# Overlapping the first own-weight product with the edge-count loop: PSUM placement, bank hand-over and order of the layer-0 products

A Trainium2 kernel in raw Bass, reviewed for correctness before it was run.

## The reference

~~~python
import numpy as np
import jax
import jax.numpy as jnp
def _softmax(x, axis=-1):
    return jax.nn.softmax(x, axis=axis)
def _gelu(x):
    return jax.nn.gelu(x, approximate=True)
def _silu(x):
    return jax.nn.silu(x)
def _sigmoid(x):
    return jax.nn.sigmoid(x)
def _layernorm(x, axis=-1, eps=1e-05):
    m = jnp.mean(x, axis=axis, keepdims=True)
    v = jnp.var(x, axis=axis, keepdims=True)
    return (x - m) / jnp.sqrt(v + eps)
def _scatter_add(tgt, idx, src, axis=0):
    return tgt.at[idx].add(src)
def _segment_sum(src, seg, n):
    return jax.ops.segment_sum(src, seg, n)
kernel_name = 'mk_gnn_ffn_d1_gnn_r16_9cabc9'
def setup_inputs(seed: int=0):
    np.random.seed(seed)
    _w = jnp.asarray
    def _rec_inputs():
        import jax
        import jax.numpy as jnp
        _gk = jax.random.key(seed)
        x = -0.0002117 + 1 * jax.random.normal(jax.random.fold_in(_gk, 1), (625, 1024), jnp.float32)
        _s = jax.random.randint(jax.random.fold_in(_gk, 2), (5000,), 0, 625, jnp.int32)
        _d = jax.random.randint(jax.random.fold_in(_gk, 3), (5000,), 0, 625, jnp.int32)
        _loop = jnp.arange(625, dtype=jnp.int32)
        src = jnp.concatenate([_s, _d, _loop])
        dst = jnp.concatenate([_d, _s, _loop])
        _o = jnp.argsort(dst, stable=True)
        src = src[_o]
        dst = dst[_o]
        return (x, src, dst)
    x, src, dst = _rec_inputs()
    def _L0_gnn_setup():
        import jax, jax.numpy as jnp
        import numpy as np
        N_NODES = 25000
        N_EDGES = 25000
        D = 1024
        def _sage_layer(h, edge_src, edge_dst, deg_inv, W_self, W_neigh, b):
            msg = h[edge_src]
            agg = jax.ops.segment_sum(msg, edge_dst, num_segments=h.shape[0])
            mean = agg * deg_inv[:, None]
            return h @ W_self + mean @ W_neigh + b
        key = jax.random.key(seed)
        ks = jax.random.split(key, 8)
        s = 1.0 / np.sqrt(D)
        return {'x': jax.random.normal(ks[0], (N_NODES, D), dtype=jnp.float32), 'edge_src': jax.random.randint(ks[1], (N_EDGES,), 0, N_NODES, dtype=jnp.int32), 'edge_dst': jax.random.randint(ks[2], (N_EDGES,), 0, N_NODES, dtype=jnp.int32), 'W_self0': jax.random.normal(ks[3], (D, D), dtype=jnp.float32) * s, 'W_neigh0': jax.random.normal(ks[4], (D, D), dtype=jnp.float32) * s, 'b0': jnp.zeros((D,), dtype=jnp.float32), 'W_self1': jax.random.normal(ks[5], (D, D), dtype=jnp.float32) * s, 'W_neigh1': jax.random.normal(ks[6], (D, D), dtype=jnp.float32) * s, 'b1': jnp.zeros((D,), dtype=jnp.float32)}
    _L0_gnn_all = _L0_gnn_setup()
    _L0_gnn_in = {k: v for k, v in _L0_gnn_all.items() if k in ('W_self0', 'W_neigh0', 'b0', 'W_self1', 'W_neigh1', 'b1')}
    del _L0_gnn_all
    def _L0_ffn_setup():
        import jax, jax.numpy as jnp
        import numpy as np
        HIDDEN_SIZE = 1024
        NUM_EXPERTS = 8
        MOE_INTERMEDIATE_SIZE = 1408
        NUM_EXPERTS_PER_TOK = 2
        SHARED_EXPERT_INTERMEDIATE_SIZE = 176
        B, T = (2, 1024)
        W_SCALE = 0.02
        key = jax.random.key(seed)
        ks = jax.random.split(key, 8)
        H, E, I, SI = (HIDDEN_SIZE, NUM_EXPERTS, MOE_INTERMEDIATE_SIZE, SHARED_EXPERT_INTERMEDIATE_SIZE)
        return {'x': jax.random.normal(ks[0], (B, T, H), jnp.float32), 'gate_w': jax.random.normal(ks[1], (E, H), jnp.float32) * W_SCALE, 'experts_gate_up': jax.random.normal(ks[2], (E, 2 * I, H), jnp.float32) * W_SCALE, 'experts_down': jax.random.normal(ks[3], (E, H, I), jnp.float32) * W_SCALE, 'shared_gate_w': jax.random.normal(ks[4], (SI, H), jnp.float32) * W_SCALE, 'shared_up_w': jax.random.normal(ks[5], (SI, H), jnp.float32) * W_SCALE, 'shared_down_w': jax.random.normal(ks[6], (H, SI), jnp.float32) * W_SCALE, 'shared_expert_gate_w': jax.random.normal(ks[7], (1, H), jnp.float32) * W_SCALE}
    _L0_ffn_all = _L0_ffn_setup()
    _L0_ffn_in = {k: v for k, v in _L0_ffn_all.items() if k in ('gate_w', 'experts_gate_up', 'experts_down', 'shared_gate_w', 'shared_up_w', 'shared_down_w', 'shared_expert_gate_w')}
    del _L0_ffn_all
    return {'x': x, 'src': src, 'dst': dst, 'L0_gnn_W_self0': _L0_gnn_in['W_self0'], 'L0_gnn_W_neigh0': _L0_gnn_in['W_neigh0'], 'L0_gnn_b0': _L0_gnn_in['b0'], 'L0_gnn_W_self1': _L0_gnn_in['W_self1'], 'L0_gnn_W_neigh1': _L0_gnn_in['W_neigh1'], 'L0_gnn_b1': _L0_gnn_in['b1'], 'L0_ffn_gate_w': _L0_ffn_in['gate_w'], 'L0_ffn_experts_gate_up': _L0_ffn_in['experts_gate_up'], 'L0_ffn_experts_down': _L0_ffn_in['experts_down'], 'L0_ffn_shared_gate_w': _L0_ffn_in['shared_gate_w'], 'L0_ffn_shared_up_w': _L0_ffn_in['shared_up_w'], 'L0_ffn_shared_down_w': _L0_ffn_in['shared_down_w'], 'L0_ffn_shared_expert_gate_w': _L0_ffn_in['shared_expert_gate_w']}
def reference(x, src, dst, L0_gnn_W_self0, L0_gnn_W_neigh0, L0_gnn_b0, L0_gnn_W_self1, L0_gnn_W_neigh1, L0_gnn_b1, L0_ffn_gate_w, L0_ffn_experts_gate_up, L0_ffn_experts_down, L0_ffn_shared_gate_w, L0_ffn_shared_up_w, L0_ffn_shared_down_w, L0_ffn_shared_expert_gate_w):
    import jax
    import jax.numpy as jnp
    def _L0_gnn_ref(x, edge_src, edge_dst, W_self0, W_neigh0, b0, W_self1, W_neigh1, b1):
        import jax, jax.numpy as jnp
        import numpy as np
        N_NODES = 25000
        N_EDGES = 25000
        D = 1024
        def _sage_layer(h, edge_src, edge_dst, deg_inv, W_self, W_neigh, b):
            msg = h[edge_src]
            agg = jax.ops.segment_sum(msg, edge_dst, num_segments=h.shape[0])
            mean = agg * deg_inv[:, None]
            return h @ W_self + mean @ W_neigh + b
        N = x.shape[0]
        deg = jax.ops.segment_sum(jnp.ones_like(edge_dst, dtype=x.dtype), edge_dst, num_segments=N)
        deg_inv = 1.0 / jnp.maximum(deg, 1.0)
        h = jax.nn.relu(_sage_layer(x, edge_src, edge_dst, deg_inv, W_self0, W_neigh0, b0))
        out = _sage_layer(h, edge_src, edge_dst, deg_inv, W_self1, W_neigh1, b1)
        return out
    def _L0_ffn_ref(x, gate_w, experts_gate_up, experts_down, shared_gate_w, shared_up_w, shared_down_w, shared_expert_gate_w):
        import jax, jax.numpy as jnp
        import numpy as np
        HIDDEN_SIZE = 1024
        NUM_EXPERTS = 8
        MOE_INTERMEDIATE_SIZE = 1408
        NUM_EXPERTS_PER_TOK = 2
        SHARED_EXPERT_INTERMEDIATE_SIZE = 176
        B, T = (2, 1024)
        W_SCALE = 0.02
        Bx, Tx, H = x.shape
        E = gate_w.shape[0]
        I = experts_down.shape[2]
        x_flat = x.reshape(Bx * Tx, H)
        logits = x_flat @ gate_w.T
        scores = jax.nn.softmax(logits, axis=-1)
        _, topk_ids = jax.lax.top_k(scores, NUM_EXPERTS_PER_TOK)
        in_topk = jax.nn.one_hot(topk_ids, E, dtype=x.dtype).sum(axis=1)
        w = scores * in_topk
        gu = jnp.einsum('nh,eih->nei', x_flat, experts_gate_up)
        g, u = (gu[..., :I], gu[..., I:])
        h = jax.nn.silu(g) * u
        expert_out = jnp.einsum('nei,ehi->neh', h, experts_down)
        out = jnp.einsum('neh,ne->nh', expert_out, w)
        shared = jax.nn.silu(x_flat @ shared_gate_w.T) * (x_flat @ shared_up_w.T) @ shared_down_w.T
        shared_weight = jax.nn.sigmoid(x_flat @ shared_expert_gate_w.T)
        out = out + shared_weight * shared
        return out.reshape(Bx, Tx, H)
    x = x + _L0_gnn_ref(_layernorm(x, axis=-1), src, dst, L0_gnn_W_self0, L0_gnn_W_neigh0, L0_gnn_b0, L0_gnn_W_self1, L0_gnn_W_neigh1, L0_gnn_b1)
    x = x + _L0_ffn_ref(_layernorm(x, axis=-1)[None], L0_ffn_gate_w, L0_ffn_experts_gate_up, L0_ffn_experts_down, L0_ffn_shared_gate_w, L0_ffn_shared_up_w, L0_ffn_shared_down_w, L0_ffn_shared_expert_gate_w)[0]
    return x
_drawn_inputs = setup_inputs
def setup_inputs(seed=0):
    import zlib
    import numpy as np
    out = dict(_drawn_inputs(seed))
    spreads = {'L0_gnn_b0': (0.0, 0.1), 'L0_gnn_b1': (0.0, 0.1)}
    factors = {'L0_ffn_shared_expert_gate_w': 22.479}
    for name, (base, spread) in spreads.items():
        noise = np.random.default_rng([zlib.crc32(name.encode()), seed]).standard_normal(out[name].shape)
        drawn = base * np.exp(spread * noise) if base else spread * noise
        out[name] = jnp.asarray(drawn.astype(out[name].dtype))
    for name, factor in factors.items():
        out[name] = (out[name] * factor).astype(out[name].dtype)
    return out
~~~

## The kernel before

This version passed the check below.

Parts that the change does not touch are left out, as marked.

~~~python
import numpy as np
import concourse.bass as bass
from concourse import mybir
from contextlib import ExitStack, contextmanager
F32 = mybir.dt.float32
F32R = mybir.dt.float32r
F16 = mybir.dt.float16
I32 = mybir.dt.int32
ALU = mybir.AluOpType
ACT = mybir.ActivationFunctionType
AX = mybir.AxisListType
N = 625
TP = 125
NT = 5
D = 1024
KC = 8
NE = 8
NEDGE = 10625
EC = NEDGE // TP
GE = 5
NG = EC // GE
RING = 15
HW = 314
IC = 11
NB = 5
YROWS = 2 * N + NB * 128
UNIT = 2048
NRAW = 4
NHL = 2
SW = 362
EPS = 1e-5
# ... lines 32 to 36 left out
class Engine:
# ... lines 38 to 44 left out
    def wait(self, *tokens):
        for sem, n in tokens:
            if n > self.seen.get(id(sem), 0):
                self.seen[id(sem)] = n
                self.ops.append(lambda e, s=sem, v=n: e.wait_ge(s, v))
    def run(self, fn):
        self.ops.append(fn)
    def do(self, fn, counter=None):
        c = counter or self.main
        c.n += c.step
        self.ops.append(lambda e, s=c.sem, k=c.step: fn(e).then_inc(s, k))
        return (c.sem, c.n)
    def then(self, fn):
# ... lines 58 to 82 left out
def build(nc, x, src, dst, b0, b1, wn0, ws0, wn1, ws1, sgu, sd, wgu, wd, out):
    ctx = ExitStack()
    with ctx:
        def sem(name):
            return ctx.enter_context(nc.semaphore(name))
        def sb(name, shape, dt):
            return ctx.enter_context(nc.sbuf_tensor(name, shape, dt))
# ... lines 90 to 197 left out
        sl = [at(f"sl{i}", [128, 128], F32, 134144 + 512 * i) for i in range(NB)]
        he = [at(f"he{i}", [128, 128], F32, (105472 + 512 * i) if i < 4 else 136704) for i in range(NB)]
        Pl = at("Pl", [128, NT, 640], F16, 107520)
        gtl = at("gtl", [128, NT, NE, NE], F32, 107520)
        wh.append(at("wh2", [128, UNIT], F32R, 117760))
        wl.append(at("wl2", [128, UNIT], F32R, 125952))
        wh.append(at("wh3", [128, UNIT], F32R, R1 + 8192))
        wl.append(at("wl3", [128, UNIT], F32R, R1 + 28672))
        acc = at("acc", [128, NT, D], F32, R1)
        ylo = at("ylo", [128, NT, D], F32, R1 + 20480)
        yhi = [at("yhi0", [128, NT, 512], F32, 97280), at("yhi1", [128, NT, 512], F32, R2)]
        at("end", [128, 8], F32, RX + 9216)
        ps = ctx.enter_context(nc.psum_tensor("ps", [128, 4096], F32))
        def bank(k):
            return ps[:, 512 * k:512 * k + 512]
        x2d = nc.dram_tensor("x2d", [N, D], F32, kind="Internal").ap()
        yd = nc.dram_tensor("yd", [YROWS, D], F32, kind="Internal").ap()
        yd_half = yd.rearrange("r (h c) -> (r h) c", h=2)
        accd = nc.dram_tensor("accd", [N, D], F32, kind="Internal").ap()
# ... lines 217 to 219 left out
        def registers(eng, into, ap, top=None):
            eng.run(lambda e: into.extend(nc.values_load_multi_w_load_instructions(
                ap, engines=[eng.kind], min_val=0 if top else None, max_val=top, bass_reorder=False)[1]))
        def dma_counter(name):
            return Counter(sem(name), 16)
# ... lines 225 to 230 left out
        for w in (wn0, ws0, wn1, ws1):
            for q in range(4):
                units.append((w[q // 2, q % 2] if len(w.shape) == 4 else w[q], 128, UNIT))
        units += [(sgu[0], 128, 4 * SW), (sgu[1], 128, 4 * SW), (sd, 128, UNIT)]
        U_SH = 16
        U_FF = 19
# ... lines 237 to 241 left out
        raw_dma = [dma_counter(f"s_raw{i}") for i in range(NRAW)]
        loaded, conv_hi, conv_lo, unit_done = {}, {}, {}, {}
        next_conv = [0]
        t_accd, last_z2 = [], []
        def slot(u):
            if u == U_FF - 1:
                return 3
            return u % 2 if u < U_FF else (u - U_FF) % 3
        def lay_there(u):
            if u == U_FF - 1:
# ... lines 252 to 254 left out
            if u < U_FF + 2:
                last = u - 2 if u < U_FF else u - 3
            else:
                last = u - 3
            return [unit_done[last]] if last >= 0 else []
        def load(u):
            ap, p, n = units[u]
            if u >= NRAW:
                sp.wait(conv_hi[u - NRAW], conv_lo[u - NRAW])
            loaded[u] = sp.do(lambda e: e.dma_start(raw[u % NRAW][0:p, 0:n], ap), raw_dma[u % NRAW])
        def convert(u, rest=None):
            rest = rest or dve
            if u >= len(units):
# ... lines 268 to 271 left out
            _, p, n = units[u]
            r, h, l = raw[u % NRAW], wh[slot(u)], wl[slot(u)]
            act.wait(loaded[u])
            act.wait(*lay_there(u))
            rest.wait(*lay_there(u))
            conv_hi[u] = act.do(lambda e: e.activation(h[0:p, 0:n], r[0:p, 0:n], ACT.Copy))
            rest.wait(loaded[u], conv_hi[u])
            conv_lo[u] = rest.do(lambda e: e.tensor_tensor(l[0:p, 0:n], r[0:p, 0:n], h[0:p, 0:n].bitcast(F32),
                                                          ALU.subtract))
        next_load = [0]
        def load_ahead(u):
            while next_load[0] <= min(u + NRAW - 1, len(units) - 1):
                if next_load[0] >= NRAW and next_load[0] - NRAW not in conv_lo:
                    break
                load(next_load[0])
# ... lines 287 to 296 left out
        pool.do(lambda e: e.memset(tri[:, :], 1.0))
        pool.do(lambda e: e.memset(zero16[:, :], 0.0))
        pool.do(lambda e: e.memset(before[:, :, :], 1.0))
        pool.do(lambda e: e.iota(tokid[:, :], [[TP, NT]], base=0, channel_multiplier=1,
                                 allow_small_or_imprecise_dtypes=True))
        t_mem = pool.do(lambda e: e.iota(iota[:, :], [[1, 642]], base=0, channel_multiplier=0,
                                         allow_small_or_imprecise_dtypes=True))
        pool.wait(t_mem)
        pool.do(lambda e: e.affine_select(out=ident[:, :], in_=ident[:, :], compare_op=ALU.not_equal, fill=1.0,
# ... lines 306 to 317 left out
        def layer_norm_deviation(j):
            dve.wait(dve.main.now())
            dve.then(lambda e: e.bn_aggr(mv[0:TP, j, :], st[0:TP, j, :, :]))
            t = dve.do(lambda e: e.tensor_scalar(sd_[0:TP, j:j + 1], mv[0:TP, j, 1:2], EPS, None, ALU.add))
            act.wait(t)
            t = act.do(lambda e: e.activation(sd_[0:TP, j:j + 1], sd_[0:TP, j:j + 1], ACT.Sqrt))
# ... lines 324 to 329 left out
        free = {k: () for k in range(8)}
        def split_from_psum(hi_ap, lo_ap, p_ap, ready, banks):
            act.wait(ready)
            th = act.do(lambda e: e.activation(hi_ap, p_ap, ACT.Copy))
            dve.wait(ready, th)
            tl = dve.do(lambda e: e.tensor_tensor(lo_ap, p_ap, hi_ap.bitcast(F32), ALU.subtract))
            for k in banks:
                free[k] = (th, tl)
            return th, tl
        def turn(src_ap, j, hT, lT, banks=(6, 7)):
            for q, k in enumerate(banks):
                pe.wait(*free[k])
                pe.wait(t_const)
                def mm(e, q=q, k=k):
                    for i in range(4):
                        r = e.transpose(bank(k)[:, TP * i:TP * i + TP], src_ap[:, 128 * (4 * q + i):128 * (4 * q + i) + 128],
                                        ident[0:TP, 0:TP])
                    return r
                t = pe.do(mm)
                o = (slice(None), slice(4 * q, 4 * q + 4), slice(TP * j, TP * j + TP))
                last = split_from_psum(hT[o], lT[o], bank(k)[:, 0:500].rearrange("p (a b) -> p a b", a=4), t, [k])
            return last
        load_ahead(0)
        pool.do(lambda e: e.iota(thr[:, :], [[128, 4]], base=128, channel_multiplier=0,
                                 allow_small_or_imprecise_dtypes=True))
        for t in onehot:
            t_pad = pool.do(lambda e, t=t: e.memset(t[:, :, 0, 626:HW * 2], 1.0))
        t_pad = pool.do(lambda e: e.memset(hTh[:, :, 625:640].bitcast(F32), 0.0))
        t_pad = pool.do(lambda e: e.memset(hTl[:, :, 625:640].bitcast(F32), 0.0))
        t_norm = {}
        for j in range(NT + 2):
# ... lines 361 to 363 left out
            if j >= 2:
                pe.wait(t_norm[j - 2])
                t_hT = turn(h1[0:TP, j - 2, :], j - 2, hTh, hTl, (2 * j % 8, 2 * j % 8 + 1))
            if j < NT:
                t_norm[j] = layer_norm_apply(h1[0:TP, j, :], x1[0:TP, j, :], j, t_dev)
            if j == NT:
                convert(0)
        convert(1, pool)
        dve.wait(t_edges, t_const, t_pad)
        dve.do(lambda e: e.tensor_copy(srcf[0:TP, :], srci[0:TP, :]))
# ... lines 374 to 379 left out
        def ends_to_tiles():
# ... lines 381 to 387 left out
            dve.then(lambda e: e.tensor_tensor(over[0:NG], ends[0:NG, :].unsqueeze(2).to_broadcast([NG, 2, 4]),
                                               thr[0:NG, :].unsqueeze(1).to_broadcast([NG, 2, 4]), ALU.is_ge))
            t_tiles.append(dve.do(lambda e: e.tensor_reduce(tiles[0:NG, :], over[0:NG], AX.X, ALU.add)))
        def tiles_to_row():
            def row_of_tiles(e):
# ... lines 393 to 395 left out
            dve.wait(pe.do(row_of_tiles))
            t_win.append(dve.do(lambda e: e.tensor_copy(win[:, :], bank(5)[0:1, 256:256 + 2 * NG])))
            free[5] = tuple(t_win)
        oh_t, oh_read, by_scalar = {}, {}, []
        def on_scalar(c):
            return c >= RING and (c % GE == 1 or (c % GE == 3 and c // GE % 2 == 0))
        def one_hots(cs):
            for c in cs:
                hot, src_ap, dst_ap = ohs[c % RING][0:TP, 0:626], srcf[0:TP, c:c + 1], dstf[0:TP, c:c + 1]
                if c >= RING:
                    dve.wait(oh_read[(c - RING) // GE])
                if on_scalar(c):
                    act.wait(oh_read[(c - RING) // GE], t_nsrc)
                    a = away[len(by_scalar) % 2][0:TP, 0:626]
                    act.wait(*by_scalar[-2:-1])
                    act.then(lambda e, c=c, a=a: e.activation(a, iota[0:TP, 0:626], ACT.Abs, bias=nsrcf[0:TP, c:c + 1]))
                    t = act.do(lambda e, hot=hot, a=a: e.activation(hot, a, ACT.Relu, bias=ones[0:TP, 0:1], scale=-1.0))
                    by_scalar.append(t)
                else:
                    t = dve.do(lambda e, hot=hot, src_ap=src_ap: e.tensor_scalar(hot, iota[0:TP, 0:626], src_ap, None,
                                                                                 ALU.is_equal))
                oh_t[c] = (t, dve.do(lambda e, c=c, dst_ap=dst_ap: e.tensor_scalar(
                    ohd[c % RING][0:TP, :], iota[0:TP, 0:640], dst_ap, None, ALU.is_equal)))
        def tokens_by_weights(u0, hT, lT, ready, evac):
            pe.wait(*ready)
            for half in range(2):
                for kq in range(2):
                    u = u0 + 2 * half + kq
                    pe.wait(conv_hi[u], conv_lo[u])
                    for j in range(NT):
                        if kq == 0:
                            pe.wait(*free[j])
                        def mm(e, half=half, kq=kq, j=j, u=u):
                            for i in range(4):
                                k = 4 * kq + i
                                a, b = hT[:, k, TP * j:TP * j + TP], lT[:, k, TP * j:TP * j + TP]
                                wv, wlv = (w[slot(u)][:, 512 * i:512 * i + 512] for w in (wh, wl))
                                first = k == 0
                                e.matmul(bank(j)[0:TP, :], a, wlv, start=first, stop=False)
                                e.matmul(bank(j)[0:TP, :], a, wv, start=False, stop=False)
                                r = e.matmul(bank(j)[0:TP, :], b, wv, start=False, stop=(k == KC - 1))
                            return r
                        t = pe.do(mm)
                        if kq == 1:
                            evac(half, j, t)
                    unit_done[u] = t
                    if u < 2:
                        (ends_to_tiles, tiles_to_row)[u]()
                    convert(u + 2)
                    if u < 4:
                        one_hots(range(RING * u // 4, RING * (u + 1) // 4))
        z_t = []
        def evac_z(half, j, t):
            z_t.extend(split_from_psum(zh[0:TP, 4 * half:4 * half + 4, j, :], zl[0:TP, 4 * half:4 * half + 4, j, :],
                                       bank(j)[0:TP, :].rearrange("p (a b) -> p a b", a=4), t, [j]))
        pe.wait(t_pad)
        tokens_by_weights(0, hTh, hTl, t_hT, evac_z)
        pool.wait(pool.do(lambda e: e.memset(xres[:, 0, :], 0.0)), unit_done[0])
        for i in range(10):
            t_zero = pool.do(lambda e, i=i: e.dma_start(yd[128 * i:128 * i + 128, :], xres[:, 0, :]), s_z)
        pe.wait(*t_win)
        lowest_highest = []
        for n in range(2):
            registers(pe, lowest_highest, win[:, NG * n:NG * n + NG])
        for k in range(8):
            pe.wait(*free[k])
        def zero_banks(e):
            for k in range(7):
                r = e.matmul(bank(k), zero16[:, :], iota[:, 0:512], start=True, stop=False, skip_group_check=True)
            return r
        pe.do(zero_banks)
        def count(e, g, t):
            a0, a1 = 640 * t, 640 * t + 2 * HW
            for c in range(GE * g, GE * g + GE):
                a = a0
                while a < a1:
                    z = min(a1, (a // 512 + 1) * 512)
                    e.matmul(ps[:, a:z], ohd[c % RING][0:TP, 128 * t:128 * t + 128], ohs[c % RING][0:TP, a - a0:z - a0],
                             start=False, stop=False, skip_group_check=True)
                    a = z
        for g in range(NG):
            one_hots(range(max(RING, GE * g), max(RING, GE * g + GE)))
            for c in range(GE * g, GE * g + GE):
                pe.wait(*oh_t[c])
            for t in range(NT):
                with pe.branch(lambda g=g, t=t: lowest_highest[g] < t + 1):
                    with pe.branch(lambda g=g, t=t: lowest_highest[NG + g] > t - 1):
                        pe.run(lambda e, g=g, t=t: count(e, g, t))
            oh_read[g] = pe.do(lambda e: e.matmul(bank(7)[:, 0:128], zero16[:, :], iota[:, 0:128], start=True, stop=True))
        def close_banks(e):
            for k in range(7):
                r = e.matmul(bank(k), zero16[:, :], iota[:, 0:512], start=False, stop=True, skip_group_check=True)
            return r
        dve.wait(pe.do(close_banks), t_zero)
        counts = ps[:, 0:640 * NT].rearrange("p (t s) -> p t s", t=NT)
        dve.then(lambda e: e.tensor_scalar(deg[:, :].unsqueeze(2), counts[:, :, 626:627], 1.0, None, ALU.max))
        t_deg = dve.main.now()
        act.wait(t_deg)
        an_t = [act.do(lambda e, t=t: e.activation(an[:, t, 0:626], counts[:, t, 0:626], ACT.Copy)) for t in range(NT)]
        for k, t in enumerate((0, 1, 2, 3, 3, 4, 4, 4)):
            free[k] = (an_t[t],)
        dve.then(lambda e: e.reciprocal(dinv[:, :], deg[:, :]))
        for t in range(NT):
            t_diag = dve.do(lambda e, t=t: e.tensor_scalar(diag[:, t, :], ident[:, :], dinv[:, t:t + 1], None, ALU.mult))
        t_degmax = dve.do(lambda e: e.tensor_reduce(degmax[:, :], deg[:, :], AX.X, ALU.max))
        big = []
        def products(first, low, last):
            pe.run(first)
            with pe.branch(lambda: big[0] > 256):
                pe.run(low)
            return pe.do(last)
        r_done, w_done = {}, {}
        dve.wait(t_small)
        act.wait(t_small)
        def own(o):
            u = 4 + o // 2
            ka = 4 * (o % 2)
            pe.wait(conv_hi[u], conv_lo[u], *free[ka], *free[ka + 1])
            def mm(e):
                for k in range(KC):
                    w0 = 1024 * (o % 2) + 128 * k
                    wv, wlv = (w[slot(u)][:, w0:w0 + 128] for w in (wh, wl))
                    for lhs, rhs in ((wv, hTh), (wv, hTl), (wlv, hTh)):
                        for q in range(2):
                            r = e.matmul(bank(ka + q)[:, 0:HW], lhs, rhs[:, k, HW * q:HW * q + HW],
                                         start=(k == 0 and lhs is wv and rhs is hTh),
                                         stop=(k == KC - 1 and lhs is wlv))
                return r
            t = pe.do(mm)
            if o % 2 == 1:
                unit_done[u] = t
                convert(u + 2)
        def others(o):
            ka = 4 * (o % 2)
            kn = ka + 2
            pe.wait(*free[kn], *free[kn + 1])
            def part(z, a, start, stop):
                def mm(e):
                    for s in range(NT):
                        for q in range(2):
                            r = e.matmul(bank(kn + q)[:, 0:HW], z[0:TP, o, s, :], a[0:TP, s, HW * q:HW * q + HW],
                                         start=(start and s == 0), stop=(stop and s == NT - 1))
                    return r
                return mm
            t = products(part(zh, ath, True, False), part(zh, atl, False, False), part(zl, ath, False, True))
            def in_two(ap):
                return ap[:, 0:2 * HW].rearrange("p (q n) -> p q n", q=2)
            def banks(k):
                return ps[:, 512 * k:512 * k + 1024].rearrange("p (q n) -> p q n", q=2)[:, :, 0:HW]
            r = r32[o % 2]
            if o >= 2:
                dve.wait(*r_done[o - 2])
            dve.wait(t, *t_dinvB)
            dve.then(lambda e: e.tensor_tensor(in_two(r), banks(kn), in_two(dinvB), ALU.mult))
            dve.then(lambda e: e.tensor_tensor(in_two(r), banks(ka), in_two(r), ALU.add))
            t = dve.main.now()
            for k in range(ka, ka + 4):
                free[k] = (t,)
            act.wait(t)
            th = act.do(lambda e: e.activation(yTh[:, o, 0:2 * HW], r[:, 0:2 * HW], ACT.Relu, bias=b0t[:, o:o + 1]))
            dve.wait(th)
            dve.then(lambda e: e.tensor_scalar(r[:, 0:2 * HW], r[:, 0:2 * HW], b0t[:, o:o + 1], 0.0, ALU.add, ALU.max))
            tl = dve.do(lambda e: e.tensor_tensor(yTl[:, o, 0:2 * HW], r[:, 0:2 * HW], yTh[:, o, 0:2 * HW].bitcast(F32),
                                                  ALU.subtract))
            r_done[o] = (th, tl)
        own(0)
        pe.wait(*an_t, t_diag, t_degmax)
        at_t, t_dinvB = [], []
        def turn_counts(s, k):
            pe.wait(*free[k], *free[k + 1])
            def mm(e):
                for t in range(NT):
                    r = e.transpose(ps[0:TP, 512 * k + 128 * t:512 * k + 128 * t + 128], an[:, t, TP * s:TP * s + TP],
                                    ident[:, :])
                return r
            t = pe.do(mm)
            at_t.extend(split_from_psum(ath[0:TP, s, :], atl[0:TP, s, :], ps[0:TP, 512 * k:512 * k + 640], t, [k, k + 1]))
            return t
        def spread_degrees(k):
            pe.wait(*free[k], *free[k + 1])
            def mm(e):
                for t in range(NT):
                    e.matmul(ps[:, 512 * k + 128 * t:512 * k + 128 * t + 128], ones[:, :], diag[:, t, :], start=True,
                             stop=True)
                return e.transpose(ps[0:1, 512 * k + 768:512 * k + 896], degmax[:, :], ident[:, :])
            t = pe.do(mm)
            act.wait(t)
            tb = act.do(lambda e: e.activation(dinvB[:, :], ps[:, 512 * k:512 * k + 640], ACT.Copy))
            dve.wait(t, tb)
            dve.do(lambda e: e.tensor_reduce(degmax[0:1, :], ps[0:1, 512 * k + 768:512 * k + 896], AX.X, ALU.max))
            dve.wait(dve.main.now())
            t = dve.do(lambda e: e.tensor_copy(degtop[:, :], degmax[0:1, :]))
            free[k] = free[k + 1] = (tb, t)
            t_dinvB.extend((tb, t))
        turn_counts(0, 4)
        turn_counts(1, 6)
        spread_degrees(2)
        turn_counts(2, 4)
        turn_counts(3, 6)
        t_an = turn_counts(4, 2)
        act.wait(t_an)
        t_xr = act.do(lambda e: e.dma_start(xres[0:TP, :, :], x_t), dma_counter("s_xr"))
        own(1)
        pe.wait(*at_t, *z_t, *t_dinvB)
        registers(pe, big, degtop[:, :])
        others(0)
        others(1)
        for o in range(2, KC):
            own(o)
            others(o)
        t_yT = [t for o in range(KC) for t in r_done[o]]
        z2_t = []
        def evac_z2(half, j, t):
            c = slice(512 * half, 512 * half + 512)
            z2_t.extend(split_from_psum(z2h[0:TP, j, c], z2l[0:TP, j, c], bank(j)[0:TP, :], t, [j]))
        act.wait(*t_yT)
        t_b1 = act.do(lambda e: e.dma_start(b1t[:, :], b1), dma_counter("s_b1"))
        pe.wait(*free[7])
        def token_degrees(e):
            for j in range(NT):
                r = e.matmul(bank(7)[0:TP, j:j + 1], dinvB[0:1, TP * j:TP * j + TP], ones[0:1, 0:1], start=True, stop=True)
            return r
        dve.wait(pe.do(token_degrees))
        t_dinvT = dve.do(lambda e: e.tensor_copy(dinvT[0:TP, :], bank(7)[0:TP, 0:NT]))
        free[7] = (t_dinvT,)
        dve.wait(t_xr, t_b1)
        for j in range(NT):
            t_xr = dve.do(lambda e, j=j: e.tensor_tensor(xres[0:TP, j, :], xres[0:TP, j, :], b1t[0:TP, :], ALU.add))
        tokens_by_weights(8, yTh, yTl, t_yT, evac_z2)
        res_t = {}
        def evac_self(half, j, t):
            c = slice(512 * half, 512 * half + 512)
            dve.wait(t, t_xr)
            t = dve.do(lambda e: e.tensor_tensor(xres[0:TP, j, c], bank(j)[0:TP, :], xres[0:TP, j, c], ALU.add))
            free[j] = (t,)
            res_t[half, j] = t
        tokens_by_weights(12, yTh, yTl, t_yT, evac_self)
        s_x2 = [dma_counter("s_x20"), dma_counter("s_x21")]
        x2_sent, x2_turned, x2T_t = {}, {}, {}
        pe.wait(*z2_t)
        def neighbours(j, half):
            k = half
            pe.wait(*free[k])
            c = slice(512 * half, 512 * half + 512)
            def part(a, z, start, stop):
                def mm(e):
                    for s in range(NT):
                        r = e.matmul(bank(k)[0:TP, :], a[0:TP, s, TP * j:TP * j + TP], z[0:TP, s, c],
                                     start=(start and s == 0), stop=(stop and s == NT - 1))
                    return r
                return mm
            t = products(part(ath, z2h, True, False), part(atl, z2h, False, False), part(ath, z2l, False, True))
            dve.wait(t, res_t[half, j], t_dinvT)
            t = dve.do(lambda e: e.scalar_tensor_tensor(out=xres[0:TP, j, c], in0=bank(k)[0:TP, :],
                                                        scalar=dinvT[0:TP, j:j + 1], in1=xres[0:TP, j, c], op0=ALU.mult,
                                                        op1=ALU.add))
            free[k] = (t,)
            dve.wait(t)
# ... lines 654 to 667 left out
        GB = (2, 3, 4, 5, 0)
        V = slice(0, TP)
        def shared_gate_up(j):
            k = GB[j]
            pe.wait(*x2T_t[j], *free[k])
            for u in (U_SH, U_SH + 1):
                pe.wait(conv_hi[u], conv_lo[u])
            def mm(e):
                o = bank(k)[V, 0:SW]
                for i in range(KC):
                    a_, b_ = (w[:, i, TP * j:TP * j + TP] for w in (x2Th, x2Tl))
                    s, c = slot(U_SH + i // 4), slice(SW * (i % 4), SW * (i % 4) + SW)
                    e.matmul(o, a_, wl[s][:, c], start=(i == 0), stop=False)
                    e.matmul(o, a_, wh[s][:, c], start=False, stop=False)
                    r = e.matmul(o, b_, wh[s][:, c], start=False, stop=(i == KC - 1))
                return r
            sh_t[j] = pe.do(mm)
            dve.wait(sh_t[j])
            lg_t[j] = dve.do(lambda e: e.tensor_copy(lg[V, j, :], bank(k)[V, 352:SW]))
# ... lines 687 to 695 left out
        def shared_turn(j, k):
            pe.wait(hs_t[j], *free[k])
            def mm(e):
                for c, n in ((0, 128), (1, 48)):
                    r = e.transpose(bank(k)[0:n, TP * c:TP * c + TP], hs[V, j, 128 * c:128 * c + n], ident[0:TP, 0:TP])
                return r
            t = pe.do(mm)
            act.wait(t)
            parts = [((slice(0, n), c, slice(TP * j, TP * j + TP)), bank(k)[0:n, TP * c:TP * c + TP])
                     for c, n in ((0, 128), (1, 48))]
            for o, p_ap in parts:
                th = act.do(lambda e, o=o, p_ap=p_ap: e.activation(hsTh[o], p_ap, ACT.Copy))
            dve.wait(t, th)
            for o, p_ap in parts:
# ... lines 710 to 714 left out
        DOWN = ((1, 2), (3, 4), (5, 0), (1, 2), (3, 4))
        def shared_down(j):
            u = U_SH + 2
            pe.wait(conv_hi[u], conv_lo[u], *hsT_t[j])
            for half in range(2):
                k = DOWN[j][half]
                pe.wait(*free[k])
                def mm(e, half=half, k=k):
                    for c in range(2):
                        a_, b_ = (w[:, c, TP * j:TP * j + TP] for w in (hsTh, hsTl))
                        w0 = 1024 * c + 512 * half
                        wv, wlv = (w[slot(u)][:, w0:w0 + 512] for w in (wh, wl))
                        e.matmul(bank(k)[V, :], a_, wlv, start=(c == 0), stop=False)
                        e.matmul(bank(k)[V, :], a_, wv, start=False, stop=False)
                        r = e.matmul(bank(k)[V, :], b_, wv, start=False, stop=(c == 1))
                    return r
                down_t[j, half] = pe.do(mm)
        def shared_sum(j):
            for half in range(2):
# ... lines 734 to 736 left out
                t = dve.do(lambda e, k=k, c=c: e.scalar_tensor_tensor(
                    out=xres[V, j, c], in0=bank(k)[V, :], scalar=sw[V, j:j + 1], in1=xres[V, j, c], op0=ALU.mult,
                    op1=ALU.add))
                free[k] = (t,)
            return t
        t_prev = None
        for j in range(NT):
# ... lines 744 to 748 left out
            if j == NT - 1:
                last_z2.append(pe.main.now())
            if j >= 2:
                shared_gate_up(j - 2)
# ... lines 753 to 758 left out
        shared_gate_up(NT - 2)
        convert(U_SH + 2)
        for j in range(NT - 1):
            shared_silu(j)
        for j in range(NT - 1):
            shared_product(j)
        shared_gate_up(NT - 1)
        unit_done[U_SH] = unit_done[U_SH + 1] = sh_t[NT - 1]
        dve.wait(lg_t[NT - 1])
        dve.then(lambda e: e.tensor_reduce(mx[V, :], lg[V, :, 0:NE], AX.X, ALU.max))
# ... lines 769 to 778 left out
        dve.wait(t_ex)
        dve.then(lambda e: e.tensor_reduce(sm[V, :], ex[V, :, :], AX.X, ALU.add))
        dve.then(lambda e: e.reciprocal(rsm[V, :], sm[V, :]))
        dve.then(lambda e: e.tensor_tensor(sc[V, :, :], ex[V, :, :], rsm[V, :].unsqueeze(2).to_broadcast([TP, NT, NE]),
# ... lines 783 to 789 left out
        dve.then(lambda e: e.tensor_tensor(eq[V], eq[V], below, ALU.mult))
        dve.then(lambda e: e.tensor_tensor(gt[V], gt[V], eq[V], ALU.add))
        dve.then(lambda e: e.tensor_reduce(cnt[V], gt[V], AX.X, ALU.add))
        dve.do(lambda e: e.tensor_scalar(sel16[V], cnt[V], 1.5, None, ALU.is_lt))
        dve.then(lambda e: e.tensor_scalar(sel[V], cnt[V], 1.5, None, ALU.is_lt))
# ... lines 795 to 797 left out
        shared_down(1)
        convert(U_FF, pool)
        pe.wait(t_sel, *free[6])
        sel2d = sel16[V, :, :].rearrange("p j f -> p (j f)")
        def ranks(e):
            p, s = bank(6)[V, 0:40].rearrange("p (j f) -> p j f", j=NT), bank(6)[:, 64:72]
            e.matmul(bank(6)[V, 0:40], tri[V, 0:TP], sel2d, start=True, stop=False, skip_group_check=True)
            for j in range(NT - 1):
                e.matmul(p[:, j + 1:NT, :], ones16[V, 0:TP],
                         sel16[V, j, :].unsqueeze(1).to_broadcast([TP, NT - 1 - j, NE]), start=False,
                         stop=(j == NT - 2), skip_group_check=True)
            for j in range(NT):
                r = e.matmul(s, ones16[V, :], sel16[V, j, :], start=(j == 0), stop=(j == NT - 1), skip_group_check=True)
            return r
        t_rank = pe.do(ranks)
        dve.wait(t_eg)
        dve.then(lambda e: e.tensor_scalar(eg[V, :], eg[V, :], 1.0, None, ALU.add))
        dve.do(lambda e: e.reciprocal(sw[V, :], eg[V, :]))
        t_sw = dve.main.now()
        shared_product(NT - 1)
        dve.wait(t_rank)
        ranked = bank(6)[V, 0:40].rearrange("p (j f) -> p j f", j=NT)
        dve.do(lambda e: e.scalar_tensor_tensor(out=posm[V], in0=ranked, scalar=1.0, in1=sel[V], op0=ALU.add,
                                                op1=ALU.mult))
        t_ne = dve.do(lambda e: e.tensor_copy(ne[:, :], bank(6)[:, 64:72]))
# ... lines 823 to 826 left out
        def slot_mask(x_):
            P = Pl if x_ else Pm
            if x_ > 1:
                dve.wait(p_done[x_ - 1])
            for j in range(NT):
                mask_t[x_] = dve.do(lambda e, j=j: e.tensor_scalar(P[V, j, :], iota[V, 1:641], posm[V, j, x_:x_ + 1],
                                                                   None, ALU.is_equal))
        def slot_list(x_, k):
            P = Pl if x_ else Pm
            pe.wait(mask_t[x_], *free[k])
            def mm(e):
                for b in range(NB):
                    o = bank(k)[:, NB * x_ + b:NB * x_ + b + 1]
# ... lines 840 to 842 left out
                return r
            p_done[x_] = pe.do(mm)
            dve.wait(p_done[x_])
            c = slice(NB * x_, NB * x_ + NB)
# ... lines 847 to 918 left out
        def turn_tokens(x_, b):
            with pe.when(x_, b), act.when(x_, b), dve.when(x_, b):
                pe.wait(gather_t[x_, b])
                for q in range(2):
                    k = 6 + q
                    pe.wait(*bank_free(k))
                    def mm(e, q=q, k=k):
                        for i in range(4):
                            r = e.transpose(bank(k)[:, 128 * i:128 * i + 128],
# ... lines 928 to 1012 left out
        for x_ in range(NE):
# ... lines 1014 to 1016 left out
            for c in range(IC):
                u = u0 + c
                pe.wait(conv_hi[u], conv_lo[u])
                if u > U_FF:
                    convert(u + 2)
                for b in range(NB - 1, -1, -1):
                    with pe.when(x_, b), act.when(x_, b), dve.when(x_, b):
# ... lines 1024 to 1027 left out
                        if c == 0:
                            pe.wait(*XT_t[x_, b, 0], *XT_t[x_, b, 1])
                        def mm(e, b=b, k=k, u=u):
                            o = bank(k)[:, 0:256]
                            for i in range(KC):
# ... lines 1033 to 1056 left out
                if x_ + 1 < NE and c == 3:
                    dve.wait(*(rows_written() if x_ else t_accd))
                    slot_mask(x_ + 1)
                if x_ + 1 < NE and c == 5:
# ... lines 1061 to 1072 left out
            for half in range(2):
                for d in range(3):
                    u = u0 + IC + 3 * half + d
                    pe.wait(conv_hi[u], conv_lo[u])
                    convert(u + 2)
                    if x_ == NE - 1 and (half, d) == (0, 1):
# ... lines 1079 to 1094 left out
                    for b in range(NB - 1, -1, -1):
                        k = main_bank(b, half)
                        kb = (b, half) if b == 0 else (b, 0)
                        with pe.when(x_, b), act.when(x_, b), pool.when(x_, b):
                            if d == 0:
                                pe.wait(*bfree[kb])
                            pe.wait(*eT_t[x_, chunks[-1], b])
                            def mm(e, b=b, k=k, u=u, d=d, chunks=chunks):
                                for i, c in enumerate(chunks):
                                    wv, wlv = (w[slot(u)][:, 512 * i:512 * i + 512] for w in (wh, wl))
# ... lines 1105 to 1143 left out
def kernel(x, src, dst, L0_gnn_W_self0, L0_gnn_W_neigh0, L0_gnn_b0, L0_gnn_W_self1, L0_gnn_W_neigh1, L0_gnn_b1,
# ... lines 1145 to 1148 left out
    A = np.ascontiguousarray
# ... lines 1150 to 1176 left out
    aps = {n: nc.dram_tensor(n, a.shape, mybir.dt.from_np(a.dtype), kind="ExternalInput").ap()
           for n, a in arrays.items()}
    out = nc.dram_tensor("out", (N, D), F32, kind="ExternalOutput").ap()
# ... lines 1180 to 1183 left out
~~~

## The change

The edge-count loop leaves the tensor engine waiting for one-hot rows, so the change moves layer 0's first own-weight product, `own(0)`, into that loop, one contraction chunk after every second edge group. Its two halves go to columns that the counts do not use, the rest of bank 6 and the start of bank 7. The small marker matmul that signals each group moves to the tail of bank 6. After the loop, the count transposes use banks 0 to 5, one count copy moves to the vector engine, and `own(2)` is issued ahead of `others(1)` to keep the tensor engine fed.

~~~diff
--- before.py
+++ after.py
@@ -452,8 +452,33 @@
         tokens_by_weights(0, hTh, hTl, t_hT, evac_z)
         pool.wait(pool.do(lambda e: e.memset(xres[:, 0, :], 0.0)), unit_done[0])
         for i in range(10):
             t_zero = pool.do(lambda e, i=i: e.dma_start(yd[128 * i:128 * i + 128, :], xres[:, 0, :]), s_z)
+        def own_place(o):
+            if o == 0:
+                return ps[:, 3200:3968].rearrange("p (q n) -> p q n", q=2)[:, :, 0:HW]
+            return ps[:, 2048 * (o % 2):2048 * (o % 2) + 1024].rearrange("p (q n) -> p q n", q=2)[:, :, 0:HW]
+        def own(o):
+            u = 4 + o // 2
+            pe.wait(conv_hi[u], conv_lo[u])
+            if o:
+                pe.wait(*free[4 * (o % 2)], *free[4 * (o % 2) + 1])
+            def mm(e, ks=range(KC)):
+                for k in ks:
+                    w0 = 1024 * (o % 2) + 128 * k
+                    wv, wlv = (w[slot(u)][:, w0:w0 + 128] for w in (wh, wl))
+                    for lhs, rhs in ((wv, hTh), (wv, hTl), (wlv, hTh)):
+                        for q in range(2):
+                            r = e.matmul(own_place(o)[:, q, :], lhs, rhs[:, k, HW * q:HW * q + HW],
+                                         start=(k == 0 and lhs is wv and rhs is hTh),
+                                         stop=(k == KC - 1 and lhs is wlv))
+                return r
+            if o == 0:
+                return mm
+            t = pe.do(mm)
+            if o % 2 == 1:
+                unit_done[u] = t
+                convert(u + 2)
         pe.wait(*t_win)
         lowest_highest = []
         for n in range(2):
             registers(pe, lowest_highest, win[:, NG * n:NG * n + NG])
@@ -472,17 +497,21 @@
                     z = min(a1, (a // 512 + 1) * 512)
                     e.matmul(ps[:, a:z], ohd[c % RING][0:TP, 128 * t:128 * t + 128], ohs[c % RING][0:TP, a - a0:z - a0],
                              start=False, stop=False, skip_group_check=True)
                     a = z
+        own_first = own(0)
         for g in range(NG):
             one_hots(range(max(RING, GE * g), max(RING, GE * g + GE)))
             for c in range(GE * g, GE * g + GE):
                 pe.wait(*oh_t[c])
             for t in range(NT):
                 with pe.branch(lambda g=g, t=t: lowest_highest[g] < t + 1):
                     with pe.branch(lambda g=g, t=t: lowest_highest[NG + g] > t - 1):
                         pe.run(lambda e, g=g, t=t: count(e, g, t))
-            oh_read[g] = pe.do(lambda e: e.matmul(bank(7)[:, 0:128], zero16[:, :], iota[:, 0:128], start=True, stop=True))
+            if g % 2 == 0 and g < 2 * KC:
+                pe.run(lambda e, g=g: own_first(e, [g // 2]))
+            oh_read[g] = pe.do(lambda e: e.matmul(bank(6)[:, 448:512], zero16[:, :], iota[:, 0:64], start=True, stop=True,
+                                                 skip_group_check=True))
         def close_banks(e):
             for k in range(7):
                 r = e.matmul(bank(k), zero16[:, :], iota[:, 0:512], start=False, stop=True, skip_group_check=True)
             return r
@@ -490,10 +519,12 @@
         counts = ps[:, 0:640 * NT].rearrange("p (t s) -> p t s", t=NT)
         dve.then(lambda e: e.tensor_scalar(deg[:, :].unsqueeze(2), counts[:, :, 626:627], 1.0, None, ALU.max))
         t_deg = dve.main.now()
         act.wait(t_deg)
-        an_t = [act.do(lambda e, t=t: e.activation(an[:, t, 0:626], counts[:, t, 0:626], ACT.Copy)) for t in range(NT)]
-        for k, t in enumerate((0, 1, 2, 3, 3, 4, 4, 4)):
+        an_t = [act.do(lambda e, t=t: e.activation(an[:, t, 0:626], counts[:, t, 0:626], ACT.Copy))
+                for t in range(NT - 1)]
+        an_t.append(dve.do(lambda e: e.tensor_copy(an[:, NT - 1, 0:626], counts[:, NT - 1, 0:626])))
+        for k, t in enumerate((0, 1, 2, 3, 3, 4)):
             free[k] = (an_t[t],)
         dve.then(lambda e: e.reciprocal(dinv[:, :], deg[:, :]))
         for t in range(NT):
             t_diag = dve.do(lambda e, t=t: e.tensor_scalar(diag[:, t, :], ident[:, :], dinv[:, t:t + 1], None, ALU.mult))
@@ -506,26 +537,8 @@
             return pe.do(last)
         r_done, w_done = {}, {}
         dve.wait(t_small)
         act.wait(t_small)
-        def own(o):
-            u = 4 + o // 2
-            ka = 4 * (o % 2)
-            pe.wait(conv_hi[u], conv_lo[u], *free[ka], *free[ka + 1])
-            def mm(e):
-                for k in range(KC):
-                    w0 = 1024 * (o % 2) + 128 * k
-                    wv, wlv = (w[slot(u)][:, w0:w0 + 128] for w in (wh, wl))
-                    for lhs, rhs in ((wv, hTh), (wv, hTl), (wlv, hTh)):
-                        for q in range(2):
-                            r = e.matmul(bank(ka + q)[:, 0:HW], lhs, rhs[:, k, HW * q:HW * q + HW],
-                                         start=(k == 0 and lhs is wv and rhs is hTh),
-                                         stop=(k == KC - 1 and lhs is wlv))
-                return r
-            t = pe.do(mm)
-            if o % 2 == 1:
-                unit_done[u] = t
-                convert(u + 2)
         def others(o):
             ka = 4 * (o % 2)
             kn = ka + 2
             pe.wait(*free[kn], *free[kn + 1])
@@ -546,20 +559,19 @@
             if o >= 2:
                 dve.wait(*r_done[o - 2])
             dve.wait(t, *t_dinvB)
             dve.then(lambda e: e.tensor_tensor(in_two(r), banks(kn), in_two(dinvB), ALU.mult))
-            dve.then(lambda e: e.tensor_tensor(in_two(r), banks(ka), in_two(r), ALU.add))
+            dve.then(lambda e: e.tensor_tensor(in_two(r), own_place(o), in_two(r), ALU.add))
             t = dve.main.now()
-            for k in range(ka, ka + 4):
+            for k in (kn, kn + 1, *((6, 7) if o == 0 else (ka, ka + 1))):
                 free[k] = (t,)
             act.wait(t)
             th = act.do(lambda e: e.activation(yTh[:, o, 0:2 * HW], r[:, 0:2 * HW], ACT.Relu, bias=b0t[:, o:o + 1]))
             dve.wait(th)
             dve.then(lambda e: e.tensor_scalar(r[:, 0:2 * HW], r[:, 0:2 * HW], b0t[:, o:o + 1], 0.0, ALU.add, ALU.max))
             tl = dve.do(lambda e: e.tensor_tensor(yTl[:, o, 0:2 * HW], r[:, 0:2 * HW], yTh[:, o, 0:2 * HW].bitcast(F32),
                                                   ALU.subtract))
             r_done[o] = (th, tl)
-        own(0)
         pe.wait(*an_t, t_diag, t_degmax)
         at_t, t_dinvB = [], []
         def turn_counts(s, k):
             pe.wait(*free[k], *free[k + 1])
@@ -587,21 +599,23 @@
             t = dve.do(lambda e: e.tensor_copy(degtop[:, :], degmax[0:1, :]))
             free[k] = free[k + 1] = (tb, t)
             t_dinvB.extend((tb, t))
         turn_counts(0, 4)
-        turn_counts(1, 6)
+        turn_counts(1, 0)
         spread_degrees(2)
         turn_counts(2, 4)
-        turn_counts(3, 6)
-        t_an = turn_counts(4, 2)
+        turn_counts(3, 0)
+        t_an = turn_counts(4, 4)
         act.wait(t_an)
         t_xr = act.do(lambda e: e.dma_start(xres[0:TP, :, :], x_t), dma_counter("s_xr"))
         own(1)
         pe.wait(*at_t, *z_t, *t_dinvB)
         registers(pe, big, degtop[:, :])
         others(0)
+        own(2)
         others(1)
-        for o in range(2, KC):
+        others(2)
+        for o in range(3, KC):
             own(o)
             others(o)
         t_yT = [t for o in range(KC) for t in r_done[o]]
         z2_t = []
~~~

## The check

The check is the build for the chip, then a run in the instruction-level simulator with its race detector on. The run must end, and the outputs must be finite and agree with the reference within bounds. The ways it can end:

A. it passes
B. a data race: two accesses to the same memory (SBUF, PSUM or DRAM) that nothing orders, a PSUM bank conflict among them
C. a semaphore race: a wait that different increments can meet, or an increment or clear that is not ordered with a wait and can change what the wait sees
D. deadlock or hang: instructions wait on each other for ever, whether the build finds the cycle, the simulator stops, or the run times out
E. NaN or inf turns up in an output or on the way
F. wrong values: finite, but they differ from the reference by more than the check allows
G. a read of memory that was never written or still holds another tile's data, or an access out of bounds
H. the build refuses the kernel: no space, an operand or instruction that the hardware rules do not allow, or a check of the builder such as low-precision accumulation
I. the chip stops the program with an error

## The review, before the run

**Least trusted: bank 6 during the count loop**

Counts occupy `ps[:, 0:3200]`. Tile t = 4 writes columns 2560 to 3187, so its last 116 columns (3072 to 3187) are bank 6, columns 0 to 115. They hold sources 512 and up, and the degree column, 2560 + 626 = 3186.

`own_place(0)` takes `ps[:, 3200:3968]` as two rows of 384. Half q = 0 is bank 6, columns 128 to 441. Half q = 1 is bank 7, columns 0 to 313. The marker is `bank(6)[:, 448:512]`. Addresses are disjoint and no operand crosses a bank.

Written-bits are not per operand. The Trainium skill's PSUM page says that a matmul that starts a group clears the bits of the whole 2 KiB bank in every quadrant it writes. Later matmuls without the flag then overwrite where the bit is clear. Three accumulations now share bank 6:

- `zero_banks` sets all bits once so that `count` can add with `start=False`.
- `own_first` at k = 0 uses `start=True` on q = 0 and clears the count bits.
- The marker uses `start=True` after each of the 17 groups and clears the bank again. Formerly it was in bank 7, where nothing accumulated.

Trip by trip: after g = 0 the marker leaves bits set only on columns 448 to 511. At g = 2, the first k = 1 matmul for q = 0 overwrites the k = 0 partial sum. Each group's first `count` of tile 4 likewise overwrites its bank 6 columns.

After g = 16 the marker clears once more. Then `close_banks` writes zeros to all of bank 6 with `start=False`, so columns 0 to 447 are overwritten with zero.

The result is finite and wrong. All 113 nodes of tile 4 get degree max(0, 1) = 1, where the average is 17. Their counts from sources 512 and up vanish. The own term of output block 0 is zero for tokens 0 to 313. `skip_group_check=True` silences only a check. The q = 1 half is sound because nothing else writes bank 7.

**Group check**

`own_first` has no `skip_group_check`, though bank 6 has an open group. If skipped matmuls are still registered, the build or simulator could refuse it. All the other matmuls on that bank skip the check, so this is less likely.

**Checked and found safe**

- Chunks: g = 0, 2, …, 14 gives k = 0 to 7, each once, before `close_banks`.
- Weights: `conv_hi[4]` and `conv_lo[4]` exist, since `tokens_by_weights(0, …)` reaches `convert(5)`. `pe.wait(conv_hi[u], conv_lo[u])` precedes the loop. Slot 0 is released only by `unit_done[4]` in `own(1)`.
- `own(0)` skips its free waits, but `for k in range(8): pe.wait(*free[k])` ran just before.
- Count copies: scalar reads banks 0 to 4 and vector reads banks 5 and 6, with no shared bank. `act.wait(t_deg)` orders the degree read. `pe.wait(*an_t, t_diag, t_degmax)` precedes every new write.
- `free` for banks 0 to 5 names the last copy that reads each one.
- `turn_counts` on 4, 0, 4, 0, 4 and `spread_degrees(2)` avoid banks 6 and 7, and each waits for the last count copy or split that reads its pair.
- `own(1)` uses 4 and 5, `others(0)` 2 and 3, `own(2)` 0 and 1, `others(1)` 6 and 7, `others(2)` 2 and 3. `others(0)` frees 2, 3, 6 and 7 before they are reused; `others(1)` frees 4 and 5 before `own(3)`.
- `unit_done[5]` is still set by `own(3)`, after `own(2)` in program order.
- Semaphores: `oh_read` still increments once per group. `pe.run` adds no increment. No new wait cycle appears.
- Uninitialised reads: bank 6 is wholly zeroed, and bank 7's read columns are started by `own_first`.
- Shapes: `own_place(o)` is [128, 2, 314], matching `in_two(r)`.

**Chances**

A 8%, B 3%, C 1%, D 2%, E 2%, F 74%, G 2%, H 7%, I 1%.

Forecast: F

## The result

The version gave wrong values.

~~~text
output 0 (625, 1024): relative error 1.972e+00 (under 2e-2 is asked for); farthest at (620, 411): -39.196632385253906 for -2.2561800479888916
~~~

## The repair

A later version passed the same check. Against the failing version:

~~~diff
--- before.py
+++ after.py
@@ -463,35 +463,36 @@
             if o:
                 pe.wait(*free[4 * (o % 2)], *free[4 * (o % 2) + 1])
             def mm(e, ks=range(KC)):
                 for k in ks:
                     w0 = 1024 * (o % 2) + 128 * k
                     wv, wlv = (w[slot(u)][:, w0:w0 + 128] for w in (wh, wl))
                     for lhs, rhs in ((wv, hTh), (wv, hTl), (wlv, hTh)):
                         for q in range(2):
                             r = e.matmul(own_place(o)[:, q, :], lhs, rhs[:, k, HW * q:HW * q + HW],
-                                         start=(k == 0 and lhs is wv and rhs is hTh),
-                                         stop=(k == KC - 1 and lhs is wlv))
+                                         start=(o > 0 and k == 0 and lhs is wv and rhs is hTh),
+                                         stop=(o > 0 and k == KC - 1 and lhs is wlv),
+                                         skip_group_check=(o == 0))
                 return r
             if o == 0:
                 return mm
             t = pe.do(mm)
             if o % 2 == 1:
                 unit_done[u] = t
                 convert(u + 2)
         pe.wait(*t_win)
         lowest_highest = []
         for n in range(2):
             registers(pe, lowest_highest, win[:, NG * n:NG * n + NG])
         for k in range(8):
             pe.wait(*free[k])
         def zero_banks(e):
-            for k in range(7):
+            for k in range(8):
                 r = e.matmul(bank(k), zero16[:, :], iota[:, 0:512], start=True, stop=False, skip_group_check=True)
             return r
         pe.do(zero_banks)
         def count(e, g, t):
             a0, a1 = 640 * t, 640 * t + 2 * HW
             for c in range(GE * g, GE * g + GE):
                 a = a0
                 while a < a1:
                     z = min(a1, (a // 512 + 1) * 512)
@@ -503,22 +504,22 @@
             one_hots(range(max(RING, GE * g), max(RING, GE * g + GE)))
             for c in range(GE * g, GE * g + GE):
                 pe.wait(*oh_t[c])
             for t in range(NT):
                 with pe.branch(lambda g=g, t=t: lowest_highest[g] < t + 1):
                     with pe.branch(lambda g=g, t=t: lowest_highest[NG + g] > t - 1):
                         pe.run(lambda e, g=g, t=t: count(e, g, t))
             if g % 2 == 0 and g < 2 * KC:
                 pe.run(lambda e, g=g: own_first(e, [g // 2]))
-            oh_read[g] = pe.do(lambda e: e.matmul(bank(6)[:, 448:512], zero16[:, :], iota[:, 0:64], start=True, stop=True,
+            oh_read[g] = pe.do(lambda e: e.matmul(bank(6)[:, 448:512], zero16[:, :], iota[:, 0:64], start=False, stop=False,
                                                  skip_group_check=True))
         def close_banks(e):
-            for k in range(7):
+            for k in range(8):
                 r = e.matmul(bank(k), zero16[:, :], iota[:, 0:512], start=False, stop=True, skip_group_check=True)
             return r
         dve.wait(pe.do(close_banks), t_zero)
         counts = ps[:, 0:640 * NT].rearrange("p (t s) -> p t s", t=NT)
         dve.then(lambda e: e.tensor_scalar(deg[:, :].unsqueeze(2), counts[:, :, 626:627], 1.0, None, ALU.max))
         t_deg = dve.main.now()
         act.wait(t_deg)
         an_t = [act.do(lambda e, t=t: e.activation(an[:, t, 0:626], counts[:, t, 0:626], ACT.Copy))
                 for t in range(NT - 1)]
~~~

## Which parts matter

Each of these was run through the same check:

- only the part of the repair at lines 472 to 473 (from `start=(k == 0 and lhs is wv and rhs is hTh),`) of the failing version: gave wrong values, as before
- only the part of the repair at lines 488 to 488 (from `for k in range(7):`) of the failing version: gave wrong values, as before
- only the part of the repair at lines 512 to 515 (from `oh_read[g] = pe.do(lambda e: e.matmul(bank(6)[:, 448:512], zero16[:, :`) of the failing version: passed the check

## Why

**The fault.** The per-group marker moved from bank 7, where nothing accumulated, into bank 6, and kept its start flag: `oh_read[g] = pe.do(lambda e: e.matmul(bank(6)[:, 448:512], zero16[:, :], iota[:, 0:64], start=True, stop=True,`.

Its 64 columns overlap no other data. The Trainium skill's PSUM page says, however, that a starting matmul clears the written-bits of the whole 2 KiB bank in every quadrant it writes. The next matmul without the flag overwrites wherever the bit is clear.

Bank 6 holds two other running sums:

- Columns 0 to 115 belong to count tile t = 4, at `ps` columns 3072 to 3187. The degree column is among them, at 2560 + 626 = 3186.
- Columns 128 to 441 hold the q = 0 half of `own_place(0)`.

**Order of events.** After each of the 17 groups the marker clears the bits of both sums. In those columns the first matmul of each later `count` of tile 4 or chunk of `own_first` therefore starts over instead of adding to earlier groups.

After g = 16 only columns 448 to 511 have their bits set. `close_banks` then multiplies by `zero16` with `start=False`, which writes zero over columns 0 to 447.

Degrees for nodes 512 to 624 read as 0, and `1.0, None, ALU.max` makes them 1. Counts from sources 512 and up are lost for those nodes. Output block 0 loses its own term for tokens 0 to 313.

**The message.** The farthest element is in row 620, a tile 4 node (512 + 108). It is about 17 times too large: -39.2 against -2.26. The average degree is 10625 / 625 = 17, so this fits a neighbour sum that was not divided. The number was not decomposed further, since both layers and the expert block act on it.

**The repair.** The part at lines 512 to 515 passed alone. It sets the marker to `start=False, stop=False` and extends `close_banks` to eight banks.

By the code, the marker's `start=False` is the cure. It then adds zeros, or writes zeros into its own columns, and clears nothing. This removes the fault and silences no check, since `skip_group_check=True` was already there.

No run separates the two edits. By the code, closing bank 7 only adds zero to the q = 1 half, and that half was not damaged. The same page says that the last-matmul flag has no observable effect on the chip, so the `stop` change should not be the cure either.

The other two parts each left the values wrong, because the marker still cleared bank 6:

- `start=(o > 0 and ...` in `own_first` is not needed for these inputs. The single start at k = 0 also clears bank 6, but only once, at g = 0. Edges are sorted by destination, so tile 4's columns should still hold only zeros then, and the first later count may overwrite them. The edge layout lies in omitted lines, but the passing run agrees with this. Dropping that start removes the dependence on the order of edges.
- `zero_banks` over eight banks goes with that edit: without its own start, the q = 1 half needs bank 7 in a known state. That edit without eight zeroed banks, but with the marker cured, was not run.

## On a chip

Yes, it would do harm. The skill's PSUM page reports, as measured on trn2, that a starting matmul clears the bits of its whole bank and that a group damaged this way gives wrong numbers and no error. It rests on that page, on reading `start=True` as the clearing flag, and on the code; no chip run is shown.

## The review in hindsight

The forecast was right. The deciding step was to treat the bank, not the column range, as the unit that a start flag touches, and to follow it to the end: "After g = 16 the marker clears once more. Then `close_banks` writes zeros to all of bank 6 with `start=False`". The predicted degree of 1 against an average of 17 fits the reported element in row 620.

One gap is real. The review rightly lists the start in `own_first` at k = 0 as a clear of the count bits, but does not ask what bank 6 held at g = 0, and so does not say whether that clear costs anything. The destination sort in the reference and the branches on `lowest_highest` indicate that tile 4 is not reached until late groups, so that one clear costs nothing. The passing run kept that start.

The doubt about the missing `skip_group_check` on `own_first` was fairly rated as less likely. The same passing run kept that omission too, so it was no obstacle.

## What to carry to other kernels

When a matmul is moved into a PSUM bank where sums are still open, check its start flag against the whole 2 KiB bank and the quadrants it writes; disjoint columns do not protect the other sums. This holds for dummy matmuls that only carry a signal: on trn2, with a zero operand, `start=False` leaves sums in other columns alone. Place each start in time as well, since one clear while the neighbours hold only zeros can be harmless, while one between the additions of a sum loses what was added before. A zero-valued closing matmul without the flag erases any column of its output whose bit was cleared after that column's last matmul write.
